# A change to a kernel

A Trainium2 kernel in Tile. Each change is traced through the code before it is run; then its result is given, and at the end why.

## The inputs

The reference program's inputs, by name, type and shape:

~~~text
x: float32 [16, 128, 1024]
ctx_4096: float32 [16, 128, 1024]
L0_xattn_Wq: float32 [1024, 1024]
L0_xattn_bq: float32 [1024]
L0_xattn_Wk: float32 [1024, 256]
L0_xattn_bk: float32 [256]
L0_xattn_Wv: float32 [1024, 256]
L0_xattn_bv: float32 [256]
L0_xattn_Wo: float32 [1024, 1024]
L0_xattn_bo: float32 [1024]
L0_ffn_kernel: bool [1024, 1024]
L0_ffn_scale: float32 []
~~~

## The kernel

This version passes the check below.

~~~python
import math
from contextlib import ExitStack
import concourse.bass as bass
import concourse.tile as tile
from concourse import mybir
from concourse.masks import make_identity
from concourse._compat import with_exitstack
FP = mybir.dt.float32
FR = mybir.dt.float32r
U8 = mybir.dt.uint8
AF = mybir.ActivationFunctionType
ALU = mybir.AluOpType
AX = mybir.AxisListType
PSUM = bass.MemoryType.PSUM
P = 128
EPS = 1e-5
FRACTION_EXC = 0.8
class Stream:
    def __init__(self):
        self.queue, self.events, self.now, self.n = [], [], 0.0, 0
    def add(self, *gens):
        self.queue.extend(gens)
    def later(self, us, fn):
        self.n += 1
        self.events.append((self.now + us, self.n, fn))
    def fire(self):
        event = min(self.events)
        self.events.remove(event)
        self.now += event[2]() or 0.0
    def piece(self):
        while self.queue:
            try:
                self.now += next(self.queue[0])
                return True
            except StopIteration:
                self.queue.pop(0)
        return False
    def run(self, until, keep=lambda: False):
        while self.now < until or keep():
            while self.events and min(self.events)[0] <= self.now:
                self.fire()
            if not self.piece():
                if not self.events:
                    return
                self.fire()
    def drain(self):
        while self.queue or self.events:
            self.run(self.now + 1.0)
def mixed(dense, light, skip=0, every=1):
    for n, us in enumerate(dense):
        yield us
        if n >= skip and (n - skip) % every == 0:
            yield next(light, 0.0)
    yield from light
def once(fn, *args):
    fn(*args)
    yield 0.0
@with_exitstack
def kernel_body(
    ctx: ExitStack,
    tc: tile.TileContext,
    x: bass.AP,
    key_value: bass.AP,
    Wq: bass.AP,
    bq: bass.AP,
    Wk: bass.AP,
    bk: bass.AP,
    Wv: bass.AP,
    bv: bass.AP,
    Wo: bass.AP,
    bo: bass.AP,
    ffn_w: bass.AP,
    ffn_scale: bass.AP,
    out: bass.AP,
):
    nc = tc.nc
    B, S, D = x.shape
    KV = Wk.shape[1]
    F = ffn_w.shape[1]
    HD = 32
    NG = D // KV
    NI = P // HD
    NA = KV // P
    NC = D // P
    XB = 3
    GB = 2
    T = GB * S
    HALF = 512
    assert S == P and F == D and NG == NI and NC == NA * NG
    n_exc = round(D * FRACTION_EXC)
    w_inh = -FRACTION_EXC / (1.0 - FRACTION_EXC)
    scale = 1.0 / math.sqrt(HD)
    const = ctx.enter_context(tc.tile_pool(name="const", bufs=1))
    dram = ctx.enter_context(tc.tile_pool(name="dram", bufs=1, space=bass.MemoryType.DRAM))
    work = ctx.enter_context(tc.tile_pool(name="work", bufs=1))
    small = ctx.enter_context(tc.tile_pool(name="small", bufs=4))
    ps_mm = ctx.enter_context(tc.tile_pool(name="ps_mm", bufs=2, space=PSUM))
    ps_tp = ctx.enter_context(tc.tile_pool(name="ps_tp", bufs=2, space=PSUM))
    ps_sc = ctx.enter_context(tc.tile_pool(name="ps_sc", bufs=4, space=PSUM))
    ident = const.tile([P, P], FP, name="ident")
    make_identity(nc, ident)
    minus_half = const.tile([P, 1], FP, name="minus_half")
    nc.gpsimd.memset(minus_half, -0.5)
    wk_sb = const.tile([P, NC, KV], FP, name="wk_sb")
    wv_sb = const.tile([P, NC, KV], FP, name="wv_sb")
    wf_sb = const.tile([P, NC, F], FR, name="wf_sb")
    bqT = const.tile([P, NA, NG], FP, name="bqT")
    bkT = const.tile([P, NA], FP, name="bkT")
    bv_b = const.tile([P, KV], FP, name="bv_b")
    bo_b = const.tile([P, D], FP, name="bo_b")
    fscale = const.tile([P, 1], FP, name="fscale")
    xs, xns, cs = {}, {}, {}
    NB = P // 32
    def load_ctx(b):
        c_t = work.tile([P, NB, NC, 32], FP, tag="ctx", name=f"ctx{b}", bufs=2)
        src = key_value[b].rearrange("(t r) (k c f) -> k r t (c f)", r=32, k=NB, c=NC)
        for k in range(NB):
            dst = c_t[k * 32 : (k + 1) * 32].rearrange("r t c f -> r t (c f)")
            nc.sync.dma_start(out=dst, in_=src[k])
        cs[b] = c_t
    def load_by_quadrants(dst, w):
        src = w.rearrange("(k c f) n -> k f c n", k=NB, f=32)
        for k in range(NB):
            nc.sync.dma_start(out=dst[k * 32 : (k + 1) * 32], in_=src[k])
    def load_x(b):
        x_t = work.tile([P, D], FP, tag="xn", name=f"xn{b}", bufs=3)
        nc.sync.dma_start(out=x_t, in_=x[b])
        xns[b] = x_t
    def load_residual(b, us=4.0):
        x_t = work.tile([P, D], FP, tag="x", name=f"x{b}", bufs=XB)
        nc.sync.dma_start(out=x_t, in_=x[b])
        xs[b] = x_t
        for k in range(4):
            cut = slice(k * D // 4, (k + 1) * D // 4)
            stream.later(
                4.0 + us * k,
                lambda cut=cut: nc.gpsimd.tensor_add(x_t[:, cut], x_t[:, cut], bo_b[:, cut]) and None,
            )
    load_ctx(0)
    load_by_quadrants(wv_sb, Wv)
    load_ctx(1)
    load_by_quadrants(wk_sb, Wk)
    load_x(0)
    load_x(1)
    nc.gpsimd.dma_start(out=bkT, in_=bk)
    nc.gpsimd.dma_start(out=bv_b, in_=bv.partition_broadcast(P))
    nc.gpsimd.dma_start(out=bqT, in_=bq.rearrange("p (a g) -> p a g", a=NA))
    nc.gpsimd.dma_start(out=fscale, in_=ffn_scale.partition_broadcast(P))
    nc.sync.dma_start(out=bo_b, in_=bo.partition_broadcast(P))
    bqs = const.tile([P, NA, NG], FP, name="bqs")
    PIECE = 1024
    RING = 8
    feed, pieces = [], []
    def want(src):
        feed.append(src)
        return len(feed) - 1
    def fetch():
        n = len(pieces)
        if n < len(feed):
            t = work.tile([P, PIECE], FP, tag="piece", name=f"piece{n}", bufs=RING)
            src = feed[n]()
            nc.sync.dma_start(out=t.rearrange("p (c n) -> p c n", c=src.shape[1]), in_=src)
            pieces.append(t)
    def q_block(r, o, k):
        src = Wq.rearrange("(r c p) n -> r p c n", r=2, p=P)[r]
        at = o * HALF + k * HALF // 2
        return src[:, :, at : at + HALF // 2]
    def o_block(r, o, k):
        src = Wo.rearrange("(r k c p) n -> r k p c n", r=2, k=2, p=P)[r, k]
        return src[:, :, o * HALF : (o + 1) * HALF]
    sums = {
        (w, n, k): dram.tile([P, PIECE], FP, name=f"{w}_{n}_{k}")
        for w in "qo"
        for n in range(1, 5)
        for k in range(2)
    }
    def want_sum(w, n, k):
        c = 4 if w == "q" else 2
        return want(lambda: sums[w, n, k].rearrange("p (c n) -> p c n", c=c))
    raws = []
    def load_ffn():
        fw = ffn_w.rearrange("(c p) n -> p c n", p=P)
        for h in range(2):
            raw = work.tile([P, NC // 2, F], U8, tag="x", name=f"raw{h}", bufs=XB)
            nc.sync.dma_start(out=raw, in_=fw[:, h * NC // 2 : (h + 1) * NC // 2])
            raws.append(raw)
    def convert_ffn():
        row_w = const.tile([P, 1], FP, name="row_w")
        nc.gpsimd.memset(row_w, 1.0)
        nc.gpsimd.affine_select(
            out=row_w,
            in_=row_w,
            compare_op=ALU.is_ge,
            fill=w_inh,
            base=n_exc % P - 1,
            pattern=[[0, 1]],
            channel_multiplier=-1,
        )
        def chunk_(c):
            raw = raws[c // (NC // 2)][:, c % (NC // 2)]
            if (c + 1) * P <= n_exc:
                nc.scalar.copy(wf_sb[:, c], raw)
            else:
                w = w_inh if c * P >= n_exc else row_w
                nc.scalar.activation(wf_sb[:, c], raw, AF.Copy, scale=w)
        for c in range(NC):
            stream.later(2.0 * c, lambda c=c: chunk_(c))
    def half_stats(stats, src, k):
        nc.vector.bn_stats(stats[:, k], src[:, k * HALF : (k + 1) * HALF])
    def normalize(dst, src, stats, name):
        mv = small.tile([P, 2], FP, tag="mv", name=f"mv_{name}")
        nc.vector.bn_aggr(mv, stats)
        ve = small.tile([P, 1], FP, tag="ve", name=f"ve_{name}")
        nc.vector.tensor_scalar_add(ve, mv[:, 1:2], EPS)
        rstd = small.tile([P, 1], FP, tag="rstd", name=f"rs_{name}")
        nc.gpsimd.tensor_tensor(rstd, ve, minus_half, ALU.pow)
        nc.vector.tensor_scalar(dst, src, mv[:, 0:1], rstd, ALU.subtract, ALU.mult)
    def new_stats(name):
        return small.tile([P, D // HALF, 6], FP, tag="stats", name=f"st_{name}")
    def accumulate(mm, pairs):
        n = len(pairs)
        for k, (lhsT, rhs) in enumerate(pairs):
            nc.tensor.matmul(mm, lhsT=lhsT, rhs=rhs, start=k == 0, stop=k == n - 1)
            if k % 2 == 1 and k < n - 1:
                yield 2 * rhs.shape[-1] / 600
    cTs, xTs, kTs, vs, qTs = {}, {}, {}, {}, {}
    HC = NC // 2
    def turned(store, srcs, grp, h, name, batches=range(GB)):
        if (grp, h) not in store:
            store[grp, h] = work.tile([P, HC, T], FP, tag="tT", name=f"{name}T{grp}_{h}", bufs=3)
        for j in batches:
            b = grp * GB + j
            src = srcs.pop(b) if h == 1 else srcs[b]
            tp = ps_tp.tile([P, HC, P], FP, tag="tp", name=f"tp_{name}{b}_{h}")
            for c in range(HC):
                at = (h * HC + c) * P
                nc.tensor.transpose(tp[:, c], src[:, at : at + P], ident)
            nc.scalar.copy(store[grp, h][:, :, j * S : (j + 1) * S], tp)
            yield 0.45
    def turn_ctx(b, h):
        grp, j = b // GB, b % GB
        if (grp, h) not in cTs:
            cTs[grp, h] = work.tile([P, HC, T], FP, tag="tT", name=f"cT{grp}_{h}", bufs=3)
        src = cs.pop(b) if h == 1 else cs[b]
        nc.vector.transpose(
            cTs[grp, h][:, :, j * S : (j + 1) * S].rearrange("p c (t n) -> p t c n", t=NB),
            src[:, :, h * HC : (h + 1) * HC],
        )
    def prep_ctx(grp, *us):
        for n, at in enumerate(us):
            stream.later(at, lambda n=n: turn_ctx(grp * GB + n % GB, n // GB))
    def prep_x(grp, h):
        yield from turned(xTs, xns, grp, h, "x")
    def chunk(store, grp, c):
        return store[grp, c // HC][:, c % HC]
    def norm_x(b):
        stats = new_stats(f"a{b}")
        for k in range(D // HALF):
            half_stats(stats, xns[b], k)
        normalize(xns[b], xns[b], stats, f"a{b}")
    def prep_k(grp):
        kT = work.tile([P, NA, T], FP, tag="kT", name=f"kT{grp}", bufs=2)
        kTs[grp] = kT
        for a in range(NA):
            mm = ps_mm.tile([P, T], FP, tag="mm", name=f"k_{grp}_{a}")
            yield from accumulate(
                mm, [(wk_sb[:, c, a * P : (a + 1) * P], chunk(cTs, grp, c)) for c in range(NC)]
            )
            nc.scalar.activation(kT[:, a], mm, AF.Identity, bias=bkT[:, a : a + 1])
            yield 0.85
    def prep_v(grp, batches=range(GB)):
        for j in batches:
            b = grp * GB + j
            v = work.tile([P, KV], FP, tag="v", name=f"v{b}", bufs=4)
            mm = ps_mm.tile([P, KV], FP, tag="mm", name=f"v_{b}")
            yield from accumulate(
                mm, [(chunk(cTs, grp, c)[:, j * S : (j + 1) * S], wv_sb[:, c]) for c in range(NC)]
            )
            nc.vector.tensor_add(v, mm, bv_b)
            vs[b] = v
            yield 0.85
    S4 = [P, NG, S]
    ADD, SUB, MULT = ALU.add, ALU.subtract, ALU.mult
    def prep_q_plain(a, at):
        for j in range(GB):
            qTs[j, a] = work.tile(S4, FP, tag="qT", name=f"qT{j}_{a}", bufs=6)
        for g in range(NG):
            mm = ps_mm.tile([P, GB, S], FP, tag="mm", name=f"q_{a}_{g}")
            k, cols = g // 2, slice(g % 2 * P, (g % 2 + 1) * P)
            yield from accumulate(
                mm,
                [
                    (
                        pieces[at[c // HC, k]].rearrange("p (c n) -> p c n", c=HC)[:, c % HC, cols],
                        chunk(xTs, 0, c),
                    )
                    for c in range(NC)
                ],
            )
            nc.scalar.activation(
                qTs[0, a][:, g], mm[:, 0], AF.Identity, bias=bqs[:, a, g : g + 1], scale=scale
            )
            nc.vector.tensor_scalar(
                qTs[1, a][:, g], mm[:, 1], scale, bqs[:, a, g : g + 1], MULT, ADD
            )
            yield 0.85
    def product(mm, pairs, start):
        for n, (part, some) in enumerate(pairs):
            for k, (lhsT, rhs) in enumerate(some):
                nc.tensor.matmul(
                    mm if part is None else mm[:, part],
                    lhsT=lhsT,
                    rhs=rhs,
                    start=start and n == k == 0,
                    stop=k == len(some) - 1,
                    skip_group_check=True,
                )
                if k % 2 == 1:
                    yield 2 * rhs.shape[-1] / 600
    def seven(name, product_of, read):
        u = ps_mm.tile([P, HALF], FP, tag="mm", name=f"{name}_u")
        yield from product_of("a11 b11", u, True)
        read(u, "c11")
        mm = ps_mm.tile([P, HALF], FP, tag="mm", name=f"{name}_c")
        yield from product_of("a12 b21", mm, True)
        read(mm, "c11")
        yield from product_of("s2 t2", u, False)
        read(u, "c12")
        mm = ps_mm.tile([P, HALF], FP, tag="mm", name=f"{name}_v")
        yield from product_of("s1 t1", mm, True)
        read(mm, "c22")
        yield from product_of("s3 t3", u, False)
        read(u, "c22")
        yield from product_of("s4 b22", mm, False)
        read(mm, "c12")
        yield from product_of("a22 t4", u, False)
        read(u, "c21")
    PRODUCTS = ["a11 b11", "a12 b21", "s2 t2", "s1 t1", "s3 t3", "s4 b22", "a22 t4"]
    def prep_q(grp):
        blocks = {"a11": (0, 0), "a12": (1, 0), "a22": (1, 1)}
        ids = {}
        for prod in PRODUCTS:
            left = prod.split()[0]
            for k in range(2):
                if left in blocks:
                    r, o = blocks[left]
                    ids[prod, k] = want(lambda r=r, o=o, k=k: q_block(r, o, k))
                else:
                    ids[prod, k] = want_sum("q", int(left[1]), k)
        def run():
            half = {}
            for h in range(2):
                for j in range(GB):
                    half[f"b{h + 1}{j + 1}"] = xTs[grp, h][:, :, j * S : (j + 1) * S]
            t = {n: work.tile(S4, FP, tag="comb", name=f"t{n}_{grp}", bufs=4) for n in range(1, 5)}
            def sum_(n, left, right):
                right = t[right] if right in t else half[right]
                nc.vector.tensor_tensor(t[n], half[left], right, SUB)
                half[f"t{n}"] = t[n]
            for us, *args in (
                (1.0, 1, "b12", "b11"),
                (2.5, 2, "b22", 1),
                (7.0, 3, "b22", "b12"),
                (9.5, 4, "b21", 2),
            ):
                stream.later(us, lambda args=args: sum_(*args))
            b0 = grp * GB
            out = {
                f"c{o + 1}{j + 1}": work.tile(S4, FP, tag="qT", name=f"qT{b0 + j}_{o}", bufs=6)
                for o in range(NA)
                for j in range(GB)
            }
            for o in range(NA):
                for j in range(GB):
                    qTs[b0 + j, o] = out[f"c{o + 1}{j + 1}"]
            written = set()
            def product_of(prod, mm, start):
                rhs = half[prod.split()[1]]
                mm = mm.rearrange("p (g n) -> p g n", g=NG)
                for k in range(2):
                    w = pieces[ids[prod, k]].rearrange("p (c n) -> p c n", c=HC)
                    yield from product(
                        mm,
                        [
                            (
                                2 * k + g,
                                [(w[:, c, g * P : (g + 1) * P], rhs[:, c]) for c in range(HC)],
                            )
                            for g in range(2)
                        ],
                        start and k == 0,
                    )
                    fetch()
            def read(mm, c):
                mm = mm.rearrange("p (g n) -> p g n", g=NG)
                if c in written:
                    other = out[c]
                else:
                    other = bqs[:, int(c[1]) - 1].unsqueeze(2).to_broadcast(S4)
                written.add(c)
                nc.vector.scalar_tensor_tensor(out[c], mm, scale, other, MULT, ADD)
            yield from seven(f"q{grp}", product_of, read)
        return run()
    yTs = {}
    def scores(b, a):
        grp, cols = b // GB, slice(b % GB * S, (b % GB + 1) * S)
        qT, kT = qTs[b, a], kTs[grp]
        tiles = [ps_sc.tile([P, NG, S], FP, tag="sc", name=f"sc_{b}_{a}_{i}") for i in range(NI)]
        for g in range(NG):
            for i in range(NI):
                rows = slice(i * HD, (i + 1) * HD)
                nc.tensor.matmul(
                    tiles[i][:, g],
                    lhsT=qT[rows, g],
                    rhs=kT[rows, a, cols],
                    start=True,
                    stop=True,
                )
        return tiles
    def exponentials(b, a, i, tile_):
        n = f"{b}_{a}_{i}"
        negm = small.tile([P, NG], FP, tag="negm", name=f"negm_{n}")
        nc.vector.tensor_reduce(negm, tile_, AX.X, ALU.max, negate=True)
        p = work.tile([P, NG, S], FP, tag="p", name=f"p_{n}", bufs=4)
        total = small.tile([P, NG], FP, tag="total", name=f"total_{n}")
        for g in range(NG):
            nc.scalar.activation(
                p[:, g],
                tile_[:, g],
                AF.Exp,
                bias=negm[:, g : g + 1],
                accum_out=total[:, g : g + 1],
            )
        return p, total
    def divide(b, a, i, p, total):
        inv = small.tile([P, NG], FP, tag="inv", name=f"inv_{b}_{a}_{i}")
        nc.vector.reciprocal(inv, total)
        nc.vector.tensor_mul(p, p, inv.unsqueeze(2).to_broadcast([P, NG, S]))
    def turn(b, a, i, p):
        tp = ps_tp.tile([P, NG, S], FP, tag="tp", name=f"tpp_{b}_{a}_{i}")
        for g in range(NG):
            nc.tensor.transpose(tp[:, g], p[:, g], ident)
        pt = work.tile([P, NG, S], FP, tag="pt", name=f"pt_{b}_{a}_{i}", bufs=4)
        nc.scalar.copy(pt, tp)
        return pt
    def weighted(b, a, pts):
        mm = ps_tp.tile([P, NG, S], FP, tag="tp", name=f"av_{b}_{a}")
        for i in range(NI):
            h = a * NI + i
            nc.tensor.matmul(
                mm[i * HD : (i + 1) * HD],
                lhsT=vs[b][:, h * HD : (h + 1) * HD],
                rhs=pts[i],
                start=True,
                stop=True,
            )
        yTs[b, a] = work.tile(S4, FP, tag="yT", name=f"yT{b}_{a}", bufs=7)
        nc.scalar.copy(yTs[b, a], mm)
    x2Ts, x2ns, x2stats = {}, {}, {}
    def out_proj(grp):
        blocks = {"b11": (0, 0), "b21": (1, 0), "b22": (1, 1)}
        ids = {}
        for prod in PRODUCTS:
            right = prod.split()[1]
            for k in range(2):
                if right in blocks:
                    r, o = blocks[right]
                    ids[prod, k] = want(lambda r=r, o=o, k=k: o_block(r, o, k))
                else:
                    ids[prod, k] = want_sum("o", int(right[1]), k)
        def run():
            b0 = grp * GB
            half = {f"a{j + 1}{a + 1}": yTs.pop((b0 + j, a)) for j in range(GB) for a in range(NA)}
            s = {n: work.tile(S4, FP, tag="comb", name=f"s{n}_{grp}", bufs=4) for n in range(1, 5)}
            def sum_(n, left, right, op):
                left = s[left] if left in s else half[left]
                right = s[right] if right in s else half[right]
                nc.vector.tensor_tensor(s[n], left, right, op)
                half[f"s{n}"] = s[n]
            for us, *args in (
                (1.0, 1, "a22", "a21", ADD),
                (2.5, 2, 1, "a11", SUB),
                (7.0, 3, "a11", "a21", SUB),
                (9.5, 4, "a12", 2, SUB),
            ):
                stream.later(us, lambda args=args: sum_(*args))
            stats = [new_stats(f"f{b0 + j}") for j in range(GB)]
            reads = dict.fromkeys(["c11", "c12", "c21", "c22"], 0)
            def product_of(prod, mm, start):
                lhsT = half[prod.split()[0]]
                for k in range(2):
                    w = pieces[ids[prod, k]].rearrange("p (c n) -> p c n", c=2)
                    for c in range(2):
                        nc.tensor.matmul(
                            mm,
                            lhsT=lhsT[:, 2 * k + c],
                            rhs=w[:, c],
                            start=start and k == c == 0,
                            stop=k == c == 1,
                            skip_group_check=True,
                        )
                    fetch()
                    yield 2 * HALF / 600
            def read(mm, c):
                j, h = int(c[1]) - 1, int(c[2]) - 1
                x_t, cols = xs[b0 + j], slice(h * HALF, (h + 1) * HALF)
                nc.vector.tensor_add(x_t[:, cols], mm, x_t[:, cols])
                reads[c] += 1
                if reads[c] < (1 if c == "c21" else 2):
                    return
                stream.later(1.0, lambda: half_stats(stats[j], x_t, h) and None)
                if c in ("c12", "c21"):
                    x2n = work.tile([P, D], FP, tag="xn", name=f"x2n{b0 + j}", bufs=3)
                    x2ns[b0 + j] = x2n
                    us = 3.0 if c == "c12" else 4.5
                    stream.later(us, lambda: normalize(x2n, x_t, stats[j], f"f{b0 + j}"))
            yield from seven(f"o{grp}", product_of, read)
        return run()
    def ffn_transpose(b):
        hi = work.tile([P, NC, S], FR, tag="x2h", name=f"x2h{b}", bufs=2)
        lo = work.tile([P, NC, S], FR, tag="x2l", name=f"x2l{b}", bufs=2)
        src = x2ns.pop(b)
        x2Ts[b] = (lo, hi)
        for h in range(NC // 4):
            tp = ps_tp.tile([P, 4, P], FP, tag="tp", name=f"tp_f{b}_{h}")
            for j in range(4):
                c = 4 * h + j
                nc.tensor.transpose(tp[:, j], src[:, c * P : (c + 1) * P], ident)
            cut = slice(4 * h, 4 * h + 4)
            nc.scalar.copy(hi[:, cut], tp)
            nc.vector.tensor_tensor(lo[:, cut], tp, hi[:, cut], ALU.subtract)
            yield 0.45
    def ffn(b):
        parts, x_t = x2Ts.pop(b), xs.pop(b)
        for h in range(F // HALF):
            cut = slice(h * HALF, (h + 1) * HALF)
            mm = ps_mm.tile([P, HALF], FP, tag="mm", name=f"f_{b}_{h}")
            pairs = [(part[:, c], wf_sb[:, c, cut]) for c in range(NC) for part in parts]
            for us in accumulate(mm, pairs):
                yield us / 4
            nc.vector.scalar_tensor_tensor(
                x_t[:, cut], mm, fscale, x_t[:, cut], ALU.mult, ALU.add
            )
            if b == B - 1:
                nc.sync.dma_start(out=out[b][:, cut], in_=x_t[:, cut])
            yield 0.43
        if b < B - 1:
            nc.sync.dma_start(out=out[b], in_=x_t)
    def attend(b, a, length):
        tiles = scores(b, a)
        stream.now += 1.2
        pts = [None] * NI
        for i in range(NI):
            def first(i=i):
                p, total = exponentials(b, a, i, tiles[i])
                stream.later(2.3, lambda: divide(b, a, i, p, total))
                def third():
                    pts[i] = turn(b, a, i, p)
                    return 0.45
                stream.later(length / 2 - 3.0, third)
            stream.later(0.7 + 2.4 * i, first)
        return pts
    def combine(w, k, part):
        if w == "q":
            a11, a12, a21, a22 = [part[r, o] for o in range(2) for r in range(2)]
            ops = [(a22, a21, a22, ADD), (a21, a11, a21, SUB), (a11, a22, a11, SUB), (a12, a12, a11, SUB)]
            order = (a22, a11, a21, a12)
        else:
            b11, b12, b21, b22 = [part[r, o] for r in range(2) for o in range(2)]
            ops = [(b11, b12, b11, SUB), (b12, b22, b12, SUB), (b22, b22, b11, SUB), (b21, b21, b22, SUB)]
            order = (b11, b22, b12, b21)
        for dst, left, right, op in ops:
            for h in range(2):
                cols = slice(h * HALF, (h + 1) * HALF)
                nc.vector.tensor_tensor(dst[:, cols], left[:, cols], right[:, cols], op)
            yield
        for n, t in enumerate(order):
            nc.sync.dma_start(out=sums[w, n + 1, k], in_=t)
    def chain(*gens):
        for gen in gens:
            yield from gen
    def spread(gen, us, then=lambda: None):
        def step():
            if next(gen, "end") != "end":
                stream.later(us, step)
            else:
                then()
        stream.later(us, step)
    def load_o_part(k):
        part = {}
        for r in range(2):
            for o in range(2):
                tag = ("x2h", "x2l")[o]
                t = work.tile([P, PIECE], FP, tag=tag, name=f"wo{k}_{r}_{o}", bufs=2)
                nc.sync.dma_start(out=t.rearrange("p (c n) -> p c n", c=2), in_=o_block(r, o, k))
                part[r, o] = t
        return part
    BLOCKS = [(r, o) for r in range(2) for o in range(2)]
    NGRP = B // GB
    with tc.manual_schedule():
        stream = Stream()
        at_q = {}
        for k in range(2):
            for o in range(2):
                for r in range(2):
                    at_q[r, o, k] = want(lambda r=r, o=o, k=k: q_block(r, o, k))
        qs, os = {1: prep_q(1)}, {}
        for grp in range(NGRP):
            os[grp] = out_proj(grp)
            if grp + 2 < NGRP:
                qs[grp + 2] = prep_q(grp + 2)
        for _ in range(RING):
            fetch()
        o_parts = [load_o_part(0)]
        def plain(a):
            return prep_q_plain(a, {(r, k): at_q[r, a, k] for r in range(2) for k in range(2)})
        for j in range(GB):
            for h in range(2):
                turn_ctx(j, h)
            stream.add(prep_v(0, [j]))
        stream.add(prep_k(0))
        stream.run(0.0, lambda: len(stream.queue) > 1)
        nc.vector.tensor_scalar_mul(bqs, bqT, scale)
        for j in range(GB):
            norm_x(j)
        def sums_of_wo():
            def then():
                o_parts.append(load_o_part(1))
                for j in range(GB):
                    load_ctx(GB + j)
                for j in range(GB):
                    load_x(GB + j)
                load_ffn()
            stream.later(4.0, lambda: spread(combine("o", 0, o_parts[0]), 1.5, then))
        stream.add(prep_x(0, 0), prep_x(0, 1), once(sums_of_wo), plain(0))
        stream.run(0.0, lambda: stream.queue)
        def get_x(b, us):
            load_x(b)
            stream.later(us, lambda: norm_x(b))
        def get_ctx(grp):
            if grp < NGRP:
                for j in range(GB):
                    load_ctx(grp * GB + j)
        def residuals(grp):
            for j in range(GB):
                load_residual(grp * GB + j, 1.0 if grp == 0 else 4.0)
        def sums_of_wq(k):
            def then():
                for _ in range(4):
                    fetch()
                if k == 1:
                    spread(combine("o", 1, o_parts[1]), 2.5)
            spread(combine("q", k, {(r, o): pieces[at_q[r, o, k]] for r, o in BLOCKS}), 1.5, then)
        def between(gen, n, fn, *args):
            for i, us in enumerate(gen):
                yield us
                if i + 1 == n:
                    fn(*args)
        for grp in range(NGRP):
            b0, b1, nxt = grp * GB, grp * GB + 1, grp + 1
            p0, p1 = b0 - 2, b0 - 1
            first, more = grp == 0, nxt < NGRP
            last = grp == NGRP - 1
            length = 17.4 if first else 24.0 if grp < NGRP - 2 else 22.0
            if first:
                stream.add(
                    once(prep_ctx, nxt, 2.0, 5.0),
                    between(plain(1), 9, sums_of_wq, 0),
                    once(sums_of_wq, 1),
                    once(turn_ctx, nxt * GB, 1),
                    once(turn_ctx, nxt * GB + 1, 1),
                    once(norm_x, nxt * GB),
                    prep_k(nxt),
                    once(get_ctx, nxt + 1),
                    once(norm_x, nxt * GB + 1),
                    prep_v(nxt),
                    prep_x(nxt, 0),
                    prep_x(nxt, 1),
                    once(convert_ffn),
                    between(qs[nxt], 40, residuals, grp),
                )
            elif more:
                stream.add(
                    once(get_x, nxt * GB, 14.0),
                    once(prep_ctx, nxt, 3.7, 8.0, 13.0, 18.0),
                    os[grp - 1],
                    once(get_ctx, nxt + 1),
                    prep_k(nxt),
                    mixed(prep_v(nxt), chain(ffn_transpose(p0), ffn_transpose(p1)), 1, 2),
                    once(get_x, nxt * GB + 1, 5.0),
                )
                if nxt < NGRP - 1:
                    stream.add(ffn(p0), mixed(ffn(p1), prep_x(nxt, 0), 12))
                else:
                    stream.add(mixed(ffn(p0), prep_x(nxt, 0), 14))
                stream.add(once(residuals, grp), prep_x(nxt, 1), qs[nxt])
            else:
                stream.add(
                    os[grp - 1],
                    mixed(ffn(p1 - 2), ffn_transpose(p0), 10, 2),
                    once(load_residual, b0, 2.0),
                    mixed(ffn(p0), ffn_transpose(p1), 8, 2),
                    once(load_residual, b1, 2.0),
                )
            if not more:
                for q in range(2 * NA):
                    b, a = grp * GB + q % GB, q // GB
                    start = stream.now
                    pts = attend(b, a, 15.0)
                    stream.later(15.0, lambda b=b, a=a, pts=pts: weighted(b, a, pts) or 1.0)
                    stream.run(start + 12.0)
                stream.drain()
                break
            for q in range(2 * NA):
                b, a = grp * GB + q % GB, q // GB
                start = stream.now
                pts = attend(b, a, length)
                if q == 2 * NA - 1:
                    stream.run(start + length - 2.0, lambda: stream.queue)
                else:
                    stream.run(start + length - 2.0)
                stream.run(stream.now, lambda: None in pts)
                weighted(b, a, pts)
                stream.now += 1.0
        stream.add(
            os[NGRP - 1],
            mixed(ffn(B - 3), ffn_transpose(B - 2), 10, 2),
            mixed(ffn(B - 2), ffn_transpose(B - 1), 8, 2),
            ffn(B - 1),
        )
        stream.drain()
_INS = [
    "x",
    "ctx_4096",
    "L0_xattn_Wq",
    "L0_xattn_bq",
    "L0_xattn_Wk",
    "L0_xattn_bk",
    "L0_xattn_Wv",
    "L0_xattn_bv",
    "L0_xattn_Wo",
    "L0_xattn_bo",
    "L0_ffn_kernel",
    "L0_ffn_scale",
]
_OUTS = [((16, 128, 1024), "float32")]
def kernel(**inputs):
    import numpy as _np
    import concourse.bacc as _bacc
    import concourse.tile as _tile
    from concourse import mybir as _mybir
    from concourse.bass_utils import run_bass_kernel_spmd as _run
    nc = _bacc.Bacc("TRN2", target_bir_lowering=False, num_devices=1)
    arrays, args = {}, []
    for name in _INS:
        a = _np.ascontiguousarray(inputs[name])
        if name == "L0_xattn_Wq":
            a = _np.ascontiguousarray(a.reshape(1024, 2, 4, 4, 32).transpose(0, 1, 3, 2, 4)).reshape(1024, 1024)
        elif name == "L0_xattn_bq":
            a = _np.ascontiguousarray(a.reshape(2, 4, 4, 32).transpose(1, 3, 0, 2)).reshape(128, 8)
        elif name == "L0_xattn_bk":
            a = _np.ascontiguousarray(a.reshape(2, 128).transpose(1, 0))
        elif name == "L0_xattn_Wo":
            a = _np.ascontiguousarray(a.reshape(2, 4, 4, 32, 1024).transpose(0, 2, 1, 3, 4)).reshape(1024, 1024)
        arrays[f"in_{name}_dram"] = a
        args.append(nc.dram_tensor(f"in_{name}_dram", a.shape, _mybir.dt.from_np(a.dtype), kind="ExternalInput").ap())
    for i, (shape, dtype) in enumerate(_OUTS):
        dt = _mybir.dt.from_np(_np.dtype(dtype))
        args.append(nc.dram_tensor(f"out_{i}_dram", shape, dt, kind="ExternalOutput").ap())
    with _tile.TileContext(nc) as tc:
        kernel_body(tc, *args)
    r = _run(nc, [arrays], core_ids=[0])
    got = tuple(r.results[0][f"out_{i}_dram"] for i in range(len(_OUTS)))
    return got[0]
~~~

## The check

Each version is built for the chip and then run in the instruction-level simulator with its race detector on. The run must end, and the outputs must be finite and agree with the reference within bounds. A version can fail by a data race, a semaphore race, a deadlock, NaN or inf, wrong values, a read of memory that it has not written, or a refusal by the build. The simulator fills memory that was never written with NaN and refuses most reads of bytes that still belong to an earlier tile. Tile gives a tile its slot at its first write; tiles of one tag take their slots in the order in which the code first writes them, while other ready work may be reordered; a deadlock over slots is found when the kernel is built.

## Change 1, to the kernel above

~~~diff
--- before.py
+++ after.py
@@ -123,7 +123,7 @@
         for k in range(NB):
             nc.sync.dma_start(out=dst[k * 32 : (k + 1) * 32], in_=src[k])
     def load_x(b):
-        x_t = work.tile([P, D], FP, tag="xn", name=f"xn{b}", bufs=3)
+        x_t = work.tile([P, D], FP, tag="xn", name=f"xn{b}", bufs=4)
         nc.sync.dma_start(out=x_t, in_=x[b])
         xns[b] = x_t
     def load_residual(b, us=4.0):
@@ -205,6 +205,26 @@
                 nc.scalar.activation(wf_sb[:, c], raw, AF.Copy, scale=w)
         for c in range(NC):
             stream.later(2.0 * c, lambda c=c: chunk_(c))
+    def through_dram(row, name, then):
+        there = dram.tile([P, NB, D // NB], FP, name=f"dram_{name}")
+        nc.sync.dma_start(out=there.rearrange("p k n -> p (k n)"), in_=row)
+        def back():
+            c_t = work.tile([P, NB, NC, 32], FP, tag="xn", name=f"turn_{name}", bufs=4)
+            src = there.rearrange("(t r) k n -> k r t n", r=32)
+            for k in range(NB):
+                dst = c_t[k * 32 : (k + 1) * 32].rearrange("r t c f -> r t (c f)")
+                nc.sync.dma_start(out=dst, in_=src[k])
+            stream.later(5.0, lambda: then(c_t))
+        stream.later(3.5, back)
+    def normalize_to_dram(src, stats, name, then):
+        row = work.tile([P, D], FP, tag="xn", name=f"row_{name}", bufs=4)
+        normalize(
+            row.rearrange("p (k c f) -> p c k f", k=NB, c=NC),
+            src.rearrange("p (c k f) -> p c k f", k=NB, c=NC),
+            stats,
+            name,
+        )
+        through_dram(row, name, then)
     def half_stats(stats, src, k):
         nc.vector.bn_stats(stats[:, k], src[:, k * HALF : (k + 1) * HALF])
     def normalize(dst, src, stats, name):
@@ -253,6 +273,21 @@
         yield from turned(xTs, xns, grp, h, "x")
     def chunk(store, grp, c):
         return store[grp, c // HC][:, c % HC]
+    def turn_x(b):
+        grp, j = b // GB, b % GB
+        x_t, stats = xns.pop(b), new_stats(f"a{b}")
+        for k in range(D // HALF):
+            half_stats(stats, x_t, k)
+        def turn(c_t, h=0):
+            if (grp, h) not in xTs:
+                xTs[grp, h] = work.tile([P, HC, T], FP, tag="tT", name=f"xT{grp}_{h}", bufs=3)
+            nc.vector.transpose(
+                xTs[grp, h][:, :, j * S : (j + 1) * S].rearrange("p c (t n) -> p t c n", t=NB),
+                c_t[:, :, h * HC : (h + 1) * HC],
+            )
+            if h == 0:
+                stream.later(1.5, lambda: turn(c_t, 1))
+        normalize_to_dram(x_t, stats, f"x{b}", turn)
     def norm_x(b):
         stats = new_stats(f"a{b}")
         for k in range(D // HALF):
@@ -454,7 +489,7 @@
                 start=True,
                 stop=True,
             )
-        yTs[b, a] = work.tile(S4, FP, tag="yT", name=f"yT{b}_{a}", bufs=7)
+        yTs[b, a] = work.tile(S4, FP, tag="yT", name=f"yT{b}_{a}", bufs=6)
         nc.scalar.copy(yTs[b, a], mm)
     x2Ts, x2ns, x2stats = {}, {}, {}
     def out_proj(grp):
@@ -509,27 +544,50 @@
                 if reads[c] < (1 if c == "c21" else 2):
                     return
                 stream.later(1.0, lambda: half_stats(stats[j], x_t, h) and None)
-                if c in ("c12", "c21"):
-                    x2n = work.tile([P, D], FP, tag="xn", name=f"x2n{b0 + j}", bufs=3)
+                if c in ("c12", "c21") and b0 + j < B - 2 * GB:
+                    us = 3.0 if c == "c12" else 4.5
+                    b = b0 + j
+                    stream.later(
+                        us,
+                        lambda: normalize_to_dram(
+                            x_t, stats[j], f"f{b}", lambda c_t: ffn_split(b, c_t)
+                        ),
+                    )
+                elif c in ("c12", "c21"):
+                    x2n = work.tile([P, D], FP, tag="xn", name=f"x2n{b0 + j}", bufs=4)
                     x2ns[b0 + j] = x2n
                     us = 3.0 if c == "c12" else 4.5
                     stream.later(us, lambda: normalize(x2n, x_t, stats[j], f"f{b0 + j}"))
             yield from seven(f"o{grp}", product_of, read)
         return run()
-    def ffn_transpose(b):
+    def new_parts(b):
         hi = work.tile([P, NC, S], FR, tag="x2h", name=f"x2h{b}", bufs=2)
         lo = work.tile([P, NC, S], FR, tag="x2l", name=f"x2l{b}", bufs=2)
+        x2Ts[b] = (lo, hi)
+    def split(b, h, tp):
+        lo, hi = (part[:, 4 * h : 4 * h + 4] for part in x2Ts[b])
+        nc.scalar.copy(hi, tp)
+        nc.vector.tensor_tensor(lo, tp, hi, ALU.subtract)
+    def ffn_transpose(b):
+        new_parts(b)
         src = x2ns.pop(b)
-        x2Ts[b] = (lo, hi)
         for h in range(NC // 4):
             tp = ps_tp.tile([P, 4, P], FP, tag="tp", name=f"tp_f{b}_{h}")
             for j in range(4):
                 c = 4 * h + j
                 nc.tensor.transpose(tp[:, j], src[:, c * P : (c + 1) * P], ident)
-            cut = slice(4 * h, 4 * h + 4)
-            nc.scalar.copy(hi[:, cut], tp)
-            nc.vector.tensor_tensor(lo[:, cut], tp, hi[:, cut], ALU.subtract)
+            split(b, h, tp)
             yield 0.45
+    def ffn_split(b, c_t, h=0):
+        if h == 0:
+            new_parts(b)
+        tp = ps_tp.tile([P, 4, P], FP, tag="tp", name=f"tp_f{b}_{h}")
+        nc.vector.transpose(
+            tp.rearrange("p c (t n) -> p t c n", t=NB), c_t[:, :, 4 * h : 4 * h + 4]
+        )
+        split(b, h, tp)
+        if h == 0:
+            stream.later(1.7, lambda: ffn_split(b, c_t, 1))
     def ffn(b):
         parts, x_t = x2Ts.pop(b), xs.pop(b)
         for h in range(F // HALF):
@@ -634,9 +692,9 @@
             stream.later(4.0, lambda: spread(combine("o", 0, o_parts[0]), 1.5, then))
         stream.add(prep_x(0, 0), prep_x(0, 1), once(sums_of_wo), plain(0))
         stream.run(0.0, lambda: stream.queue)
-        def get_x(b, us):
+        def get_x(b, us, then=norm_x):
             load_x(b)
-            stream.later(us, lambda: norm_x(b))
+            stream.later(us, lambda: then(b))
         def get_ctx(grp):
             if grp < NGRP:
                 for j in range(GB):
@@ -661,7 +719,7 @@
             p0, p1 = b0 - 2, b0 - 1
             first, more = grp == 0, nxt < NGRP
             last = grp == NGRP - 1
-            length = 17.4 if first else 24.0 if grp < NGRP - 2 else 22.0
+            length = 17.4 if first else 23.0 if grp < NGRP - 2 else 21.6
             if first:
                 stream.add(
                     once(prep_ctx, nxt, 2.0, 5.0),
@@ -679,21 +737,33 @@
                     once(convert_ffn),
                     between(qs[nxt], 40, residuals, grp),
                 )
+            elif nxt < NGRP - 1:
+                stream.add(
+                    once(prep_ctx, nxt, 3.7, 8.0, 13.0, 18.0),
+                    os[grp - 1],
+                    once(get_ctx, nxt + 1),
+                    once(get_x, nxt * GB, 6.0, turn_x),
+                    prep_k(nxt),
+                    once(get_x, nxt * GB + 1, 6.0, turn_x),
+                    prep_v(nxt),
+                    ffn(p0),
+                    ffn(p1),
+                    once(residuals, grp),
+                    qs[nxt],
+                )
             elif more:
                 stream.add(
                     once(get_x, nxt * GB, 14.0),
                     once(prep_ctx, nxt, 3.7, 8.0, 13.0, 18.0),
                     os[grp - 1],
-                    once(get_ctx, nxt + 1),
                     prep_k(nxt),
-                    mixed(prep_v(nxt), chain(ffn_transpose(p0), ffn_transpose(p1)), 1, 2),
+                    prep_v(nxt),
                     once(get_x, nxt * GB + 1, 5.0),
+                    mixed(ffn(p0), prep_x(nxt, 0), 14),
+                    once(residuals, grp),
+                    prep_x(nxt, 1),
+                    qs[nxt],
                 )
-                if nxt < NGRP - 1:
-                    stream.add(ffn(p0), mixed(ffn(p1), prep_x(nxt, 0), 12))
-                else:
-                    stream.add(mixed(ffn(p0), prep_x(nxt, 0), 14))
-                stream.add(once(residuals, grp), prep_x(nxt, 1), qs[nxt])
             else:
                 stream.add(
                     os[grp - 1],
~~~

### Trace

1. The diff in order.
   - `load_x`: tag `xn` goes from 3 to 4 slots.
   - New `through_dram` and `normalize_to_dram`: `xn` tiles `row_*` and `turn_*`, plus a DRAM tile per name.
   - New `turn_x`: `tT` tiles written by a Vector transpose.
   - `yT` goes from 7 to 6 slots.
   - `out_proj.read`: batches below 12 take the DRAM route.
   - `new_parts`, `split` and `ffn_split`: `x2h`, `x2l`, and a PSUM `tp` tile written by Vector.
   - `get_x` gains `then`; `length` becomes 23.0 and 21.6; the middle groups get a new queue, and group 6 is rewritten.

2. Space. D=1024, KV=256, NC=8, NG=4, NB=4, so `S4` is 2048 bytes and an `xn` tile 4096. Const: 512 + 8192 + 8192 + 32768 + 1024 + 4096, plus six small tiles padded to 32 = 54976. Work: ctx 8192, xn 16384, x 12288, piece 32768, tT 12288, kT 4096, v 4096, qT 12288, comb 8192, p 8192, pt 8192, yT 12288, x2h 8192, x2l 8192 = 155648. Small: (6·32 + 64)·4 = 1024. The total is 211648. The Trainium skill's SBUF page gives 224 minus 16 KiB, about 208 KiB, so about 1,200 bytes remain. PSUM stays at 2+2+4 = 8 banks.

3. Do the permuted indices agree? The normalised row puts feature c·128+k·32+f at column k·256+c·32+f. `there` is read as `"(t r) k n -> k r t n"`, giving [32,4,256] per k, and `dst` is [32,4,256] on partitions 32k..32k+31. The 32×32 transpose then puts f on partition 32k+f and r on column t·32+r of chunk c. Partition 32k+f of chunk c is feature c·128+32k+f, which is what `Wq` as `"(r c p) n"` and `wf_sb` as `"(c p) n"` expect. Middle case k=2, c=5, f=7: feature 711, row column 679, partition 71, chunk 5. The layout agrees.

4. Operands. `tp.rearrange("p c (t n) -> p t c n")` is [P,4,4,32] fp32 in PSUM and its source is SBUF. The skill's PSUM page lets Vector write 4-byte types there. `split` has ScalarE read `tp`, then Vector read `tp` with `hi` in SBUF, so only one PSUM input. These accesses share a bank across engines, and Tile orders them by bank. `normalize` gets [P,8,4,32] views and [P,1] scalars, which are legal.

5. The DRAM round trip. `there` is written by one DMA and read by four. The skill's DMA page says one queue does not order them, so a semaphore is needed. `there` is a pool tile, so Tile records the read after write, and names `dram_x4`, `dram_f0` and so on are distinct. Both directions cover the whole tile.

6. Can five `xn` tiles be live in a middle group? Run group 1 with start 0 and `now` 1.2. `os[0]` has 14 pieces of 1.71. With four `third` costs of 0.45, piece 11 ends at 21.8; `weighted` and `attend` move `now` to 24.0. Piece 12 ends at 25.7, where `read(c12)` runs. Row f0 is emitted at 29.1, then c21 is read and x4 loaded. Turn f0 comes at 33.4, with x4 live: two. Row f1 at 34.2 makes three. Row x4 at 35.5 makes three, and x4 ends.

7. Continuing: x5 is loaded at 36.8. Turn f1 at 38.5 gives turn f0, x5, turn f1: three. Turn x4 at 39.8 makes four. `ffn_split(0, h=1)` at 40.7 frees turn f0. Row x5 at 42.8 sees x5, turn f1, turn x4 and itself: four. Turn x5 comes after 46.3, with x5 gone. The maximum is exactly four and no fifth is asked for. Groups 2 to 5 start with an empty queue and the same lengths, so they repeat this.

8. Does `tT` with 3 slots stall on the fourth tile? cT(nxt,0) and cT(nxt,1) live until `prep_v` ends. Its last matmuls are emitted with the piece that ends at 44.5. xT(nxt,0) is first written by the event due at 44.8 and xT(nxt,1) 1.5 later. Both follow the last context reads in program order, so the slots can be freed. The margin is narrow for two context tiles plus two x tiles, but even xT(nxt,0) alone earlier would be only the third.

9. Are consumers emitted after producers? `ffn(p0)` pops `x2Ts` after `prep_v`, beyond 44.5; its parts were complete at 40.7. `ffn(p1)` begins about 6.8 later, past 50, while the f1 halves come near 43.7 and 46 to 47. `qs[nxt]` starts after both FFNs, about 60. x5's second transpose is due near 46.3+5+1.5 plus delays, about 55. All four quarters of `xTs` are written by then.

10. `yT` with 6 slots. In a middle group the previous four are live at the first new `weighted` (21.8) and gone by the second, so five. In group 7 the `weighted` calls fall near 16, 29 and 42, while `os[6]` ends near 31, giving at most 4+2 = 6 before the third.

11. Group 6. `os[5]` handles b=10 and 11, both below `B - 2 * GB` = 12, so the DRAM route makes both parts. `ffn(10)` runs there and `ffn(11)` in group 7 as `p1 - 2`. For 12 and up `x2ns` is filled and `ffn_transpose` pops it. `xn` holds x14, turn f10, turn f11 and later x15: four at most. `mixed(ffn(p0), prep_x(nxt, 0), 14)` issues its first transpose about 6.0 after `get_x`, later than the 5.0 of `norm_x(15)`. The dropped `get_ctx(8)` did nothing, as `grp < NGRP` fails.

12. Closures and residual tiles. `b`, `j`, `x_t` are local to each `read` call. `normalize` reads `x_t` before `ffn` adds to it. `residuals` comes after both FFNs in middle groups, so `x` holds two then; in group 6 xs[11] plus two is three. Statistics halves come at +1.0, before the +3.0 and +4.5 normalisations.

13. No fault was found. The riskiest new access is the fourth `xn` tile at row x5, closed by `ffn_split(b, c_t, 1)` having released turn f0 about two units earlier. What remains is the space margin of about 1,200 bytes and the hand timing. The forecast is a pass.

Verdict before the run: it passes the check (chance of passing: 82 in 100).

### Result

The version passed the check.

## Why change 1 passed

A near version deadlocked:

~~~text
DeadlockException: Deadlock detected!
Tile row_x5_1516 (needed by I-1523, InstTensorScalarPtr from kernel.py::237) is waiting for a slot of tag 'xn' of pool 'work' (bufs=3); all of that tag's slots are held by turn_f1_1468, turn_x4_1488, xn5_1460.
If the tiles on a line above must be live at the same time, raise bufs= for their tag or give some of them another tag.
  line 840, in kernel: with _tile.TileContext(nc) as tc:
~~~

From that version to this one:

~~~diff
--- before.py
+++ after.py
@@ -124,5 +124,5 @@
             nc.sync.dma_start(out=dst[k * 32 : (k + 1) * 32], in_=src[k])
     def load_x(b):
-        x_t = work.tile([P, D], FP, tag="xn", name=f"xn{b}", bufs=3)
+        x_t = work.tile([P, D], FP, tag="xn", name=f"xn{b}", bufs=4)
         nc.sync.dma_start(out=x_t, in_=x[b])
         xns[b] = x_t
@@ -210,5 +210,5 @@
         nc.sync.dma_start(out=there.rearrange("p k n -> p (k n)"), in_=row)
         def back():
-            c_t = work.tile([P, NB, NC, 32], FP, tag="xn", name=f"turn_{name}", bufs=3)
+            c_t = work.tile([P, NB, NC, 32], FP, tag="xn", name=f"turn_{name}", bufs=4)
             src = there.rearrange("(t r) k n -> k r t n", r=32)
             for k in range(NB):
@@ -218,5 +218,5 @@
         stream.later(3.5, back)
     def normalize_to_dram(src, stats, name, then):
-        row = work.tile([P, D], FP, tag="xn", name=f"row_{name}", bufs=3)
+        row = work.tile([P, D], FP, tag="xn", name=f"row_{name}", bufs=4)
         normalize(
             row.rearrange("p (k c f) -> p c k f", k=NB, c=NC),
@@ -490,5 +490,5 @@
                 stop=True,
             )
-        yTs[b, a] = work.tile(S4, FP, tag="yT", name=f"yT{b}_{a}", bufs=7)
+        yTs[b, a] = work.tile(S4, FP, tag="yT", name=f"yT{b}_{a}", bufs=6)
         nc.scalar.copy(yTs[b, a], mm)
     x2Ts, x2ns, x2stats = {}, {}, {}
@@ -555,5 +555,5 @@
                     )
                 elif c in ("c12", "c21"):
-                    x2n = work.tile([P, D], FP, tag="xn", name=f"x2n{b0 + j}", bufs=3)
+                    x2n = work.tile([P, D], FP, tag="xn", name=f"x2n{b0 + j}", bufs=4)
                     x2ns[b0 + j] = x2n
                     us = 3.0 if c == "c12" else 4.5
~~~

The place most likely to break is the Vector write of `row_x5` in a middle group. At that moment four `xn` tiles are live: `xn5`, which `normalize` is reading, `turn_f1`, `turn_x4` and the new row.

The near version had `bufs=3`. Its message says that `row_x5` waits while `turn_f1`, `turn_x4` and `xn5` hold every slot. None can go first: `xn5` is read by the very `normalize` that waits, and the last reads of the two turned tiles are Vector transposes emitted later, in `ffn_split(b, c_t, 1)` and `turn(c_t, 1)`. Under `tc.manual_schedule()` they stay behind it; this link is inferred from the code, while the holders come from the message.

With `bufs=4` the row takes the fourth slot. `turn_f0` is no fifth holder, because its second `ffn_split` is emitted about two units earlier.

The slot costs 4096 bytes per partition. `yT` at 7 would give 213696 bytes against about 212,800, which is about 900 too many (not run). At 6 the sum is 211648, and six slots are enough for `yT`: four tiles of the previous group plus two new ones is already an upper bound. The deciding rule, that a tile needs a free slot at its first write, comes from the check's statement and the message.

On a chip. No chip run of this version is shown, and a pass in the simulator leaves that open.

The trace in hindsight. The forecast was right. Step 7 decided it: its four live tiles at `row_x5` are the message's three holders plus the waiting row. Step 2 recounts to 211648 bytes and about 1,200 spare.

Step 11 is slightly off: "about 6.0 after `get_x`". `mixed` yields the dense piece before testing `n >= skip`, so 15 pieces of 0.427 pass, about 6.4. That first transpose also reads batch 14; batch 15 comes after it. The conclusion stands.

Step 10 overcounts. In `out_proj` the last readers of `a11`, `a12` and `a21` are products 1 and 2 and the sums due 7.0 and 9.5 after the start, so by the first new `weighted` only `a22` of the previous four is still to be read. Its five and six are upper bounds, and its conclusion that six slots suffice stands.

The result settles step 13's doubts about the space margin and the hand timing, for the build and the simulator only. No step rested on left-out lines.

To carry over. When a change adds tiles to a shared tag in a hand-scheduled kernel, list the tiles live at each first write, counting the new tile and the source that the waiting instruction itself reads, and check that they are no more than the tag's `bufs`. Then add up in bytes what the extra slot costs.
